# A change to a kernel

A Trainium2 kernel in Tile. Each change is traced through the code before it is run; then its result is given, and at the end why.

## The inputs

From the reference program:

~~~python
kernel_name = 'mk_gnn_resnorm_d1_gnn_160_9e9229'
def setup_inputs(seed: int = 0):
    np.random.seed(seed)
    _w = jnp.asarray
    def _rec_inputs():
        import jax
        import jax.numpy as jnp
        _gk = jax.random.key(seed)
        x = -1.686e-05 + 1 * jax.random.normal(jax.random.fold_in(_gk, 1), (50000, 160), jnp.float32)
        _s = jax.random.randint(jax.random.fold_in(_gk, 2), (800000,), 0, 50000, jnp.int32)
        _d = jax.random.randint(jax.random.fold_in(_gk, 3), (800000,), 0, 50000, jnp.int32)
        _loop = jnp.arange(50000, dtype=jnp.int32)
        src = jnp.concatenate([_s, _d, _loop])
        dst = jnp.concatenate([_d, _s, _loop])
        _o = jnp.argsort(dst, stable=True)
        src = src[_o]
        dst = dst[_o]
        edge_attr_4 = (-0.000107899 + 1.00008 * jax.random.normal(jax.random.fold_in(_gk, 11), (1650000, 4), jnp.float32))
        return x, src, dst, edge_attr_4
    x, src, dst, edge_attr_4 = _rec_inputs()
    def _L0_gnn_setup():
        import jax, jax.numpy as jnp
        import numpy as np
        N, E = (50000, 800000)
        MUL0, MUL1 = (64, 32)
        D = MUL0 + 3 * MUL1
        INV3 = float(1.0 / np.sqrt(3.0))
        INV6 = float(1.0 / np.sqrt(6.0))
        C0 = float(1.0 / np.sqrt(MUL0 + MUL1))
        C1 = float(np.sqrt(3.0 / (MUL0 + 2 * MUL1)))
        LIN_S = float(1.0 / np.sqrt(MUL0))
        LIN_V = float(1.0 / np.sqrt(MUL1))
        key = jax.random.key(seed)
        ks = jax.random.split(key, 10)
        x = jax.random.normal(ks[0], (N, D), dtype=jnp.float32)
        sh = jax.random.normal(ks[1], (E, 4), dtype=jnp.float32)
        edge_index = jax.random.randint(ks[2], (2, E), 0, N, dtype=jnp.int64)
        W1 = jax.random.normal(ks[3], (MUL0, MUL0), dtype=jnp.float32)
        W2 = jax.random.normal(ks[4], (MUL1, MUL0), dtype=jnp.float32)
        W3 = jax.random.normal(ks[5], (MUL0, MUL1), dtype=jnp.float32)
        W4 = jax.random.normal(ks[6], (MUL1, MUL1), dtype=jnp.float32)
        W5 = jax.random.normal(ks[7], (MUL1, MUL1), dtype=jnp.float32)
        Ws = jax.random.normal(ks[8], (MUL0, MUL0), dtype=jnp.float32)
        Wv = jax.random.normal(ks[9], (MUL1, MUL1), dtype=jnp.float32)
        return {'x': x, 'sh': sh, 'W1': W1, 'W2': W2, 'W3': W3, 'W4': W4, 'W5': W5, 'Ws': Ws, 'Wv': Wv, 'edge_index': edge_index}
    _L0_gnn_all = _L0_gnn_setup()
    _L0_gnn_in = {k: v for k, v in _L0_gnn_all.items() if k in ('W1', 'W2', 'W3', 'W4', 'W5', 'Ws', 'Wv', )}
    del _L0_gnn_all
    return {
        "x": x,
        "src": src,
        "dst": dst,
        "edge_attr_4": edge_attr_4,
        "L0_gnn_W1": _L0_gnn_in["W1"],
        "L0_gnn_W2": _L0_gnn_in["W2"],
        "L0_gnn_W3": _L0_gnn_in["W3"],
        "L0_gnn_W4": _L0_gnn_in["W4"],
        "L0_gnn_W5": _L0_gnn_in["W5"],
        "L0_gnn_Ws": _L0_gnn_in["Ws"],
        "L0_gnn_Wv": _L0_gnn_in["Wv"],
    }
~~~

## The kernel

This version passes the check below. Parts that the changes do not touch are left out, as marked.

~~~python
import math
from collections import deque
from contextlib import ExitStack
from functools import partial
import concourse.bass as bass
import concourse.tile as tile
from concourse import mybir
from concourse._compat import with_exitstack
from concourse.bass import ds
from concourse.masks import make_identity
F32 = mybir.dt.float32
I32 = mybir.dt.int32
BF16 = mybir.dt.bfloat16
U8 = mybir.dt.uint8
AF = mybir.ActivationFunctionType
ALU = mybir.AluOpType
AX = mybir.AxisListType
ET = mybir.EngineType
PSUM = bass.MemoryType.PSUM
LANDED = mybir.DependencyInfo(mybir.DependencyClass.Sync, mybir.DependencyReason.DATA)
P = 128
MUL0, MUL1 = 64, 32
D = MUL0 + 3 * MUL1
NK = 4
EPS = 1e-5
HALF = 0.5
# ... lines 27 to 30 left out
LIN_S = 1.0 / math.sqrt(MUL0)
LIN_V = 1.0 / math.sqrt(MUL1)
W = 32
QG = P // W
FB = P // NK
ND = D // FB
PG = 2
SG = 20
HEAD = 100
BP = 2
SB = 4
RP = 128
RS = 16
KM = 31
REST = 70
# ... lines 46 to 49 left out
    nb = n_nodes // nblk
    again = 9
    per_unit = P * n_nodes / n_edges
    group = max(g for g in range(1, 17)
                if g == 1 or (g + 0.2) * per_unit + 1 + 5 * math.sqrt(g * per_unit * per_unit / P) <= W)
# ... lines 55 to 59 left out
    rows = math.ceil((n_edges - eh) / row) + 2
# ... lines 61 to 65 left out
def tile_gnn_resnorm(ctx: ExitStack, tc: tile.TileContext, x, src, dst, attr, W1, W2, W3, W4, W5, Ws, Wv, out, n_edges):
    nc = tc.nc
    N = x.shape[0]
    NBLK, NB, GA, G, NU, NG, L, NH, NR, FAR = plan(N, n_edges)
    EH = NH * G * P
    degree = n_edges / N
    const = ctx.enter_context(tc.tile_pool(name="const", bufs=1))
    dram = ctx.enter_context(tc.tile_pool(name="dram", bufs=1, space=bass.MemoryType.DRAM))
    ident = const.tile([P, P], F32, name="ident")
    make_identity(nc, ident)
    eps_t = const.tile([P, 1], F32, name="eps_t")
    nc.gpsimd.memset(eps_t, EPS * HALF * HALF)
    slots = const.tile([P, P], F32, name="slots")
    nc.gpsimd.iota(slots, pattern=[[1, P]], base=0, channel_multiplier=0, allow_small_or_imprecise_dtypes=True)
    BWh = const.tile([D // 2, 2, NK, D], F32, name="BWh")
    BWk = const.tile([P, ND, D], F32, name="BWk")
    more = const.tile([1, 2], I32, name="more")
    src1 = src.rearrange("(e o) -> e o", o=1)
    xbytes = x.bitcast(U8).rearrange("n f -> (n f)")
    dst1 = dst.rearrange("(e o) -> e o", o=1)
    def weights(wp, psum):
        BS = wp.tile([MUL0, NK, D], F32, name="BS")
        BV = wp.tile([MUL1, 3, NK, D], F32, name="BV")
# ... lines 89 to 91 left out
        for name, w in (("W1", W1), ("W2", W2), ("W3", W3), ("W4", W4), ("W5", W5), ("Ws", Ws), ("Wv", Wv)):
            wsb[name] = wp.tile(list(w.shape), F32, name=name)
            nc.scalar.dma_start(wsb[name], w)
        def product(a, b):
            ra, ca = wsb[a].shape
            cb = wsb[b].shape[1]
            pt = psum.tile([ca, ra], F32, name="pt", tag="misc")
            nc.tensor.transpose(pt, wsb[a], ident[:ra, :ra])
            at = wp.tile([ca, ra], F32, name=f"{a}T")
            nc.vector.tensor_copy(at, pt)
            pp = psum.tile([ra, cb], F32, name="pp", tag="misc")
            nc.tensor.matmul(pp, at, wsb[b], start=True, stop=True)
            return pp
        def vec(rows, i):
            return rows[:, MUL0:D].rearrange("p (w i) -> p w i", i=3)[:, :, i]
        pp = product("W1", "Ws")
        nc.vector.tensor_scalar_mul(BS[:, 0, 0:MUL0], pp, C0 * LIN_S)
# ... lines 109 to 121 left out
        BVd = dram.tile([D, NK * D], F32, name="BVd")
# ... lines 123 to 128 left out
    def norm1(pool, ph, xt, n):
        y = pool.tile([P, D], F32, name="y")
        nc.vector.scalar_tensor_tensor(y[:n], ph, 0.0, xt, op0=ALU.max, op1=ALU.add)
        st = pool.tile([P, 6], F32, name="st")
        nc.vector.bn_stats(st[:n], y[:n])
        mv = pool.tile([P, 2], F32, name="mv")
        nc.vector.bn_aggr(mv[:n], st[:n])
        return y, mv
    def norm2(pool, mv, n):
        rstd = pool.tile([P, 1], F32, name="rstd")
        nc.scalar.activation(rstd[:n], mv[:n, 1:2], AF.Sqrt, bias=eps_t[:n])
        return rstd
    def norm3(o, y, mv, rstd, n):
        nc.vector.reciprocal(rstd[:n], rstd[:n])
        nc.vector.tensor_scalar(o[:n], y[:n], mv[:n, 0:1], rstd[:n], op0=ALU.subtract, op1=ALU.mult)
        return o
    def near(g):
        p = g * G * P
        return p / degree if p <= EH else EH / degree + (p - EH) / (degree - 1)
    nblocks = math.ceil(N / P)
    S = SB * P
    cuts = sorted({0, NH, NG} | {round(i * NG / 10 / SG) * SG for i in range(10)})
    parts = list(zip(cuts, cuts[1:]))
    offs = []
    for g0, g1 in parts:
        t = min((near(g) / N for g in range(g0, g1 + 1)), key=lambda t: abs(t - 0.5))
        offs.append(math.ceil(5 * math.sqrt(n_edges * max(0, t * (1 - t))) / (degree - 1) + 10))
    NSC = math.ceil(NG / SG)
    part_of = [next(i for i, (g0, g1) in enumerate(parts) if g0 <= s * SG < g1) for s in range(NSC)]
    off_of = [offs[i] for i in part_of]
    low = [max(math.floor(near(g)) - off_of[g // SG] - 1, 0) for g in range(NG)]
    low = [min(low[g:g + 2 * SG]) for g in range(NG)]
    high = [min(math.ceil(near(g)) + off_of[g // SG] + 1, N - 1) for g in range(NG)]
    seg_of = [n // S for n in low]
    NSEG = seg_of[-1] + 1
    assert seg_of == sorted(seg_of) and set(seg_of) == set(range(NSEG)) and NSEG * S >= nblocks * P
    TW = max(h - k * S for h, k in zip(high, seg_of)) + W
    first_of = [seg_of.index(k) for k in range(NSEG)]
    last_of = [max(g for g in range(NG) if low[g] < (b + 1) * P) for b in range(nblocks)]
    with tc.tile_pool(name="once", bufs=1) as once, tc.tile_pool(name="raw", bufs=2) as rawp, \
            tc.tile_pool(name="idx", bufs=2) as idxp, tc.tile_pool(name="rows", bufs=4) as rowp, \
            tc.tile_pool(name="ops", bufs=3) as op, tc.tile_pool(name="sums", bufs=3) as sump, \
            tc.tile_pool(name="ring", bufs=2) as ringp, tc.tile_pool(name="node", bufs=3) as np_, \
            tc.tile_pool(name="ahead", bufs=4) as aheadp, tc.tile_pool(name="outs", bufs=3) as outp, \
            tc.tile_pool(name="psC", bufs=1, space=PSUM) as psC, tc.tile_pool(name="psK", bufs=2, space=PSUM) as psK, \
            tc.tile_pool(name="psP", bufs=1, space=PSUM) as psP, tc.tile_pool(name="psA", bufs=3, space=PSUM) as psA, \
            tc.tile_pool(name="psM", bufs=1, space=PSUM) as psM, ExitStack() as later_pools:
        spotp, ownp = (later_pools.enter_context(tc.tile_pool(name=name, bufs=bufs))
                       for name, bufs in (("spot", 3), ("own", 2)))
        extremes = once.tile([P, 2, NSC], F32, name="extremes")
        count_ = once.tile([1, SG], F32, name="count")
        nc.gpsimd.iota(count_, pattern=[[1, SG]], base=0, channel_multiplier=0, allow_small_or_imprecise_dtypes=True)
        dev = once.tile([1, SG], F32, name="dev")
        nc.vector.memset(dev, 0.0)
        bank = psC.tile([P, 4, P], F32, name="bank")
        slotsP = bank[:, 0, :]
        nc.vector.tensor_copy(slotsP, slots)
        shareP, sumP = bank[:, 3, 64:64 + NK], bank[:, 3, 96:96 + BP * P // W]
        dq, loads = nc.sync, nc.scalar
        begun = []
        def load(s):
            q = loads if s else dq
            g0 = s * SG
            n = (min(NG, g0 + SG) - g0) * G
            if g0 >= NH:
                p0 = g0 * G * P - EH
                r6 = rawp.tile([P, P, 2 + NK], F32, name="r6")
                q.dma_start(r6[:n].rearrange("u p c -> u (p c)"),
                             edges[0, p0 * (2 + NK):(p0 + n * P) * (2 + NK)].rearrange("(u q) -> u q", u=n))
                return s, n, None, r6[:n, :, 0], r6[:n, :, 1], r6[:n, :, 2:]
            e = slice(g0 * G * P, (g0 * G + n) * P)
            ri = rawp.tile([P, 2, P], I32, name="ri")
            ra = rawp.tile([P, P, NK], F32, name="ra")
            q.dma_start(ri[:n, 0, :], src1[e].rearrange("(u p) o -> u (p o)", p=P))
            q.dma_start(ri[:n, 1, :], dst1[e].rearrange("(u p) o -> u (p o)", p=P))
            q.dma_start(ra[:n].rearrange("u p k -> u (p k)"), attr[e].rearrange("(u p) k -> u (p k)", p=P))
            return s, n, ri, None, None, ra[:n]
        def cast(loaded):
            s, n, ri, sf, df, af = loaded
            if ri is not None:
                rf = rawp.tile([P, 2, P], F32, name="rf")
                begun.append(nc.scalar.copy(rf[:n], ri[:n]))
                sf, df = rf[:n, 0, :], rf[:n, 1, :]
            return s, n, sf, df, af
        spot_of, spots_of, ring = {}, {}, {}
        def aim(s, ng, baseB):
            gs, off = slice(s * SG, s * SG + ng), off_of[s]
            g0, g1 = parts[part_of[s]]
            each = near(g0 + 1) - near(g0)
            center = idxp.tile([1, SG], I32, name="center")
            nc.vector.tensor_scalar(center, count_, each, near(g0) + (gs.start - g0) * each, op0=ALU.mult, op1=ALU.add)
            to = idxp.tile([1, SG], F32, name="to")
            nc.vector.scalar_tensor_tensor(to[:, :ng], center[:, :ng], float(-off), baseB[0:1, :ng], op0=ALU.add, op1=ALU.max)
            nc.vector.scalar_tensor_tensor(to[:, :ng], center[:, :ng], float(off), to[:, :ng], op0=ALU.add, op1=ALU.min)
            off_ = idxp.tile([1, SG], F32, name="off_")
            nc.vector.tensor_tensor(off_[:, :ng], baseB[0:1, :ng], to[:, :ng], op=ALU.not_equal)
            nc.vector.tensor_tensor(dev[:, :ng], dev[:, :ng], off_[:, :ng], op=ALU.add)
            spot = spotp.tile([1, SG], I32, name="spot")
            for k in sorted(set(seg_of[gs])):
                u = [g - gs.start for g in range(gs.start, gs.stop) if seg_of[g] == k]
                r = slice(u[0], u[-1] + 1)
                nc.vector.tensor_scalar(spot[:, r], to[:, r], float(-k * S), 0.0, op0=ALU.add, op1=ALU.max)
            spots_of[s] = spot
        def find(g):
            if g not in spot_of:
                s, u = g // SG, g % SG
                n = min(SG // 2, NG - g)
                _, v = nc.values_load_multi_w_load_instructions(
                    spots_of[s][0:1, u:u + n], engines=[ET.DVE], min_val=0, max_val=TW - W,
                    skip_runtime_bounds_check_because="held within bounds")
                for i in range(n):
                    k = seg_of[g + i]
                    spot_of[g + i] = nc.s_assert_within(v[i], low[g + i] - k * S, high[g + i] - k * S,
                                                        skip_runtime_bounds_check_because="held within bounds")
            return spot_of.pop(g)
        def place(cast_):
            s, n, sf, df, af = cast_
            ng = n // G
            first = idxp.tile([P, SG], F32, name="first")
            nc.vector.tensor_scalar(first[:n], starts[:n], df[:, 0:1], None, op0=ALU.mult)
            yield 1
            nc.tensor.matmul(bank[:, 3, :ng], ones[:n], first[:n, :ng], start=True, stop=True)
            baseB = idxp.tile([P, SG], F32, name="baseB")
            nc.vector.tensor_scalar(baseB[:, :ng], bank[:, 3, :ng], float(N - 1), None, op0=ALU.min)
            aim(s, ng, baseB)
            yield 1
            pi = bank[:, 1:3, :]
            nc.tensor.transpose(pi[:, 0, :n], sf, ident[:n, :n])
            nc.tensor.transpose(pi[:, 1, :n], df, ident[:n, :n])
            yield 1.5
            pk = psK.tile([P, NK, P], F32, name="pk")
            for k in range(NK):
                begun.append(nc.tensor.transpose(pk[:, k, :n], af[:, :, k], ident[:n, :n]))
                yield 0.75
            si = idxp.tile([P, P], I32, name="si")
            nc.vector.tensor_scalar(si[:, :n], pi[:, 0, :n], 0.0, float(N - 1), op0=ALU.max, op1=ALU.min)
            rel = idxp.tile([P, P], F32, name="rel")
            nc.vector.scalar_tensor_tensor(
                rel[:, :n].rearrange("p (g j) -> p g j", j=G), pi[:, 1, :n].rearrange("p (g j) -> p g j", j=G),
                float(N - 1), baseB[:, :ng].unsqueeze(2).to_broadcast([P, ng, G]),
                op0=ALU.min, op1=ALU.subtract)
            nc.vector.tensor_reduce(extremes[:, 0, s:s + 1], rel[:, :n], axis=AX.X, op=ALU.min)
            begun.append(nc.vector.tensor_reduce(extremes[:, 1, s:s + 1], rel[:, :n], axis=AX.X, op=ALU.max))
            placed[s] = si, rel, pk
        def gather(placed, u, n):
            xg = rowp.tile([P, PG * G, D], F32, name="xg")
            for j in range(n):
                nc.gpsimd.indirect_dma_start(
                    out=xg[:, j, :], out_offset=None, in_=x,
                    in_offset=bass.IndirectOffsetOnAxis(ap=placed[0][:, u + j:u + j + 1], axis=0))
            return [xg[:, j, :] for j in range(n)]
        def spread(placed, u, n):
            si, rel, pk = placed
            hot = op.tile([P, PG * G, W], F32, name="hot")
            nc.vector.tensor_tensor(hot[:, :n], slotsP[:, 0:W].unsqueeze(1).to_broadcast([P, n, W]),
                                    rel[:, u:u + n].unsqueeze(2).to_broadcast([P, n, W]), op=ALU.is_equal)
            ha = op.tile([P, PG * G, NK, W], F32, name="ha")
            nc.vector.tensor_tensor(ha[:, :n], hot[:, :n].unsqueeze(2).to_broadcast([P, n, NK, W]),
                                    pk[:, :, u:u + n].rearrange("p k u -> p u k").unsqueeze(3)
                                    .to_broadcast([P, n, NK, W]), op=ALU.mult)
            return ha
        written = {"misc": [], "ps": []}
        def fresh(kind):
            written[kind].append([])
        def wrote(kind, ins):
            ws = written[kind]
            for old in ws[-4] if kind == "ps" and len(ws) > 3 else []:
                tc.declare_no_dep(ins.ins, old, reason="its reader has waited for it")
            ws[-1].append(ins.ins)
            return ins
        def group_sums(p, rows, ha):
            ps = psA.tile([P, PG, D], F32, name="ps")
            fresh("ps")
            for j, xr in enumerate(rows):
                mm = nc.tensor.matmul(ps[:, j // G, :], ha[:, j].rearrange("p k w -> p (k w)"), xr,
                                      start=j % G == 0, stop=j % G == G - 1)
                if j % G == 0:
                    wrote("ps", mm)
                else:
                    written["ps"][-1].append(mm.ins)
                yield ps
        def turn_sums(p, ps):
            s, g, ng = pairs[p]
            at = sump.tile([P, PG, ND, W], F32, name="sums")
            nc.vector.transpose(at[:, :ng], ps[:, :ng].rearrange("p g (b f) -> p g b f", f=FB))
            for i in range(ng):
                k = seg_of[g + i]
                if k and g + i == first_of[k]:
# ... lines 317 to 320 left out
                here = ring[k][:, :, ds(find(g + i), W)]
                nc.vector.tensor_tensor(here, here, at[:, i], op=ALU.add)
        halves = ((0, L // 2), (L // 2, L))
        C = 2 + NK
        npacks = math.ceil(NR / RP)
        real = math.ceil((n_edges - EH) / L)
        LW = math.ceil(L / W) * W
        def row_start(r):
            lo, hi = (math.floor(r * L * (1 - 1 / degree)) - 2 * FAR - 2, math.ceil(r * L * (1 - 1 / degree)) + 2 * FAR + 2)
            return (max(lo, 0), hi if r else 0), (max(math.floor((EH + r * L) / degree) - FAR - 2, 0),
                                                  math.ceil((EH + r * L) / degree) + FAR + 2)
        edges = dram.tile([1, (row_start(NR - 1)[0][1] + L) * C], F32, name="edges")
        selves = dram.tile([1, (row_start(NR - 1)[1][1] + W) * NK], F32, name="selves")
        edge_bytes = edges.bitcast(U8).rearrange("o f -> (o f)")
        self_bytes = selves.bitcast(U8).rearrange("o f -> (o f)")
        rows_stored = [0]
        def row_table(tmp):
            NT = npacks * RP
            raw = tmp.tile([1, NT], I32, name="raw")
            at = tmp.tile([1, NT], F32, name="at")
            node = tmp.tile([1, NT], F32, name="node")
            nc.vector.memset(raw[:, NR:], 0)
            with nc.allow_non_contiguous_dma(reason="one number of each row"):
                dq.dma_start(raw[:, :NR], dst[EH:EH + NR * L].rearrange("(o r e) -> o r e", o=1, e=L)[:, :, 0])
            nz = math.ceil((row_start(0)[1][1] + W) / P)
            zeros = tmp.tile([P, nz * NK], F32, name="zeros")
            nc.vector.memset(zeros, 0.0)
            dq.dma_start(selves[0, 0:P * nz * NK].rearrange("(p f) -> p f", p=P), zeros)
            nc.gpsimd.iota(at, pattern=[[L, NT]], base=0, channel_multiplier=0, allow_small_or_imprecise_dtypes=True)
            most, least = math.ceil(EH / degree) + FAR, max(math.floor(EH / degree) - FAR, 0)
            nc.vector.tensor_scalar(node, raw, float(N), float(-most), op0=ALU.min, op1=ALU.add)
            nc.vector.scalar_tensor_tensor(node, at, 1 / degree, node, op0=ALU.mult, op1=ALU.min)
            nc.vector.tensor_scalar(node, node, float(most - least), None, op0=ALU.add)
            nc.vector.scalar_tensor_tensor(node, at, 1 / degree, node, op0=ALU.mult, op1=ALU.max)
            nc.vector.tensor_scalar(node, node, float(least), None, op0=ALU.add)
            nc.vector.tensor_copy(spots[:, :NT], node)
            nc.vector.tensor_copy(node, spots[:, :NT])
            nc.vector.scalar_tensor_tensor(at, at, node[:, 0:1], node, op0=ALU.add, op1=ALU.subtract)
            moved = raw.bitcast(F32)
            nc.vector.scalar_tensor_tensor(moved[:, :NR], raw[:, :NR], float(N), node[:, :NR],
                                           op0=ALU.min, op1=ALU.subtract)
            nc.vector.tensor_reduce(strayed[0:1, 0:1], moved[:, :NR], axis=AX.X, op=ALU.min)
            nc.vector.tensor_reduce(strayed[0:1, 1:2], moved[:, :NR], axis=AX.X, op=ALU.max)
            by_round = spots.rearrange("o (c j t i) -> o c j t i", c=npacks, j=RS, t=2)
            for t, (what, width) in enumerate(((at, C), (node, NK))):
                nc.vector.tensor_scalar(by_round[:, :, :, t, :],
                                        what.rearrange("o (c i j) -> o c j i", c=npacks, j=RS), float(4 * width), None,
                                        op0=ALU.mult)
        def pack(c):
# ... lines 370 to 374 left out
            def read():
                T["pri"] = pri = packp.tile([P, 2, L + 1], I32, name="pri")
                T["pra"] = pra = packp.tile([P, LW, NK], F32, name="pra")
                loads.dma_start(pri[:n, 0, :L], src1[e].rearrange("(r e) o -> r (e o)", e=L))
                loads.dma_start(pri[:n, 1, :L], dst1[e].rearrange("(r e) o -> r (e o)", e=L))
                loads.dma_start(pri[:n, 1, L:], dst1[e0 + L:e0 + L + n * L].rearrange("(r e) o -> r (e o)", e=L)[:, 0:1])
                loads.dma_start(pra[:n, :L].rearrange("r e k -> r (e k)"), attr[e].rearrange("(r e) k -> r (e k)", e=L))
            def begin():
                T["prow"] = rows = packp.tile([P, L + 1, C], F32, name="prow")
# ... lines 384 to 386 left out
                T["marks"] = psP.tile([P, 512], F32, name="marks")
                T["cum"] = packp.tile([P, L + 1], F32, name="cum")
                T["hit"] = packp.tile([P, L], F32, name="hit")
                T["mine"] = packp.tile([P, W, NK], F32, name="mine")
# ... lines 391 to 395 left out
            def count(h, a, e):
                rows, m, cum, hit = T["prow"], T["marks"][:n], T["cum"], T["hit"][:, a:e]
                q = slice(0, e - a)
                nc.scalar.copy(m[:, q], T["pri"][:n, 0, a:e])
                nc.vector.tensor_tensor(hit[:n, q], m[:, q], rows[:n, a:e, 1], op=ALU.is_equal)
                nc.vector.tensor_tensor(m[:, q], m[:, q], rows[:n, a + 1:e + 1, 1], op=ALU.not_equal)
                nc.vector.tensor_tensor(m[:, q], m[:, q], hit[:n, q], op=ALU.mult)
                nc.vector.tensor_tensor_scan(cum[:n, a + 1:e + 1], m[:, q], limit[:n].to_broadcast([n, e - a]),
                                             cum[:n, a:a + 1], op0=ALU.add, op1=ALU.min)
            def mark(h, a, e):
                rows, m, cum, far = T["prow"], T["marks"][:n], T["cum"], T["far"]
                q = slice(0, e - a)
                nc.vector.scalar_tensor_tensor(m[:, q], cum[:n, a:e], float(KM), m[:, q], op0=ALU.is_lt, op1=ALU.mult)
                nc.vector.scalar_tensor_tensor(far[:n, a:e], m[:, q], 0.0, cum[:n, a + 1:e + 1],
                                               op0=ALU.is_equal, op1=ALU.mult)
                nc.vector.tensor_tensor(m[:, q], m[:, q], cum[:n, a + 1:e + 1], op=ALU.mult)
            def examine(h, a, e):
                rows, m, wk = T["prow"], T["marks"][:n], T["hit"][:, a:e]
                q = slice(0, e - a)
                col = slice(2 * c + h, 2 * c + h + 1)
                nc.vector.scalar_tensor_tensor(wk[:n, q], rows[:n, a:e, 1], rows[:n, 0, 1:2], m[:, q],
                                               op0=ALU.subtract, op1=ALU.subtract)
                nc.vector.scalar_tensor_tensor(wk[:n, q], wk[:n, q], 1.0, m[:, q], op0=ALU.add, op1=ALU.mult)
                nc.vector.tensor_reduce(packed[:n, 0, col], wk[:n, q], axis=AX.X, op=ALU.min)
                nc.vector.tensor_reduce(packed[:n, 1, col], wk[:n, q], axis=AX.X, op=ALU.max)
            def aim(h, a, e):
                m, to = T["marks"][:n], T["hit"].bitcast(I32)[:n, a:e]
                q = slice(0, e - a)
                nc.vector.tensor_tensor(to, place_[:n, a:e], m[:, q], op=ALU.subtract)
                nc.vector.tensor_scalar(to, to, W - 1, W, op0=ALU.bitwise_and, op1=ALU.bitwise_or)
                nc.vector.scalar_tensor_tensor(to, m[:, q], 0.0, to, op0=ALU.is_gt, op1=ALU.mult)
            for h, (a, e_) in enumerate(halves):
                steps += [partial(f, h, a, e_) for f in (count, mark, examine, aim)]
            def close():
                rows, cum = T["prow"], T["cum"]
                nc.vector.scalar_tensor_tensor(counts[:n, 0, c:c + 1], cum[:n, L:L + 1], rows[:n, 0, 1:2], rows[:n, L, 1:2],
                                               op0=ALU.add, op1=ALU.subtract)
                f = max(0, min(n, real - 1 - r0))
                if f:
                    nc.vector.tensor_copy(counts[:f, 1, c:c + 1], cum[:f, L:L + 1])
            steps.append(close)
            def shift(b, far, what, last):
                d = 1 << b
                less, m = T["less"], T["marks"]
                mi = m[:n].bitcast(I32)
                for a, e in halves:
# ... lines 442 to 453 left out
                    yield
            def moves(far, what, all_):
                bits = KM.bit_length()
                for b in range(bits):
                    yield from shift(b, T[far].bitcast(I32), T[what], b == bits - 1 and not all_)
            def pick(a, e):
                m = T["marks"][:n, 0:e - a]
                nc.vector.tensor_scalar(m, T["hit"].bitcast(I32)[:n, a:e], float(W), None, op0=ALU.is_equal)
                pra = T["pra"][:n, a:e]
                nc.vector.tensor_tensor(pra, pra, m.unsqueeze(2).to_broadcast([n, e - a, NK]), op=ALU.mult)
            def collect():
                nc.vector.tensor_reduce(T["mine"][:n], T["pra"][:n].rearrange("p (m w) k -> p w k m", w=W),
                                        axis=AX.X, op=ALU.add)
            for far, what, all_ in (("hit", "pra", True), ("far", "prow", False)):
                g = moves(far, what, all_)
                steps += [partial(next, g, None)] * (4 * KM.bit_length() - (0 if all_ else 2))
                if all_:
                    steps += [partial(pick, a, e_) for a, e_ in halves] + [collect]
            steps += [None, None]
            steps += [None, None]
            def store(head, j):
                m = len(range(j, n, RS))
                if not m:
                    return
                ni = RP // RS
                i0 = (c * RS + j) * 2 * ni
# ... lines 480 to 483 left out
                for i in range(m):
                    p = j + i * RS
                    (lo, hi), (nlo, nhi) = row_start(r0 + p)
                    v = nc.s_assert_within(spot[i], lo * 4 * C, hi * 4 * C,
                                           skip_runtime_bounds_check_because="held within bounds")
                    put(edge_bytes, v, T["prow"][p:p + 1, :W if head else L, :])
                    if r0 + p < real:
                        v = nc.s_assert_within(spot[ni + i], nlo * 4 * NK, nhi * 4 * NK,
                                               skip_runtime_bounds_check_because="held within bounds")
                        put(self_bytes, v, T["mine"][p:p + 1, :W // 2 if head else W, :])
            def put(mem, at, what):
                size = 4 * what.shape[1] * what.shape[2]
                dq.dma_start(mem[ds(at, size)].rearrange("(o f) -> o f", o=1),
                             what.bitcast(U8).rearrange("p e c -> p (e c)"))
            def stored():
                rows_stored[0] = r0 + n
            for head, j in [(False, j) for j in range(RS)] + [(True, 0)]:
                steps += [partial(store, head, j), None]
            return steps + [stored] + [None] * REST
        def rows_of(b):
            nb = min(P, N - b * P)
            return nb, slice(b * P, b * P + nb)
        def together(b):
            bs = list(range(b // BP * BP, min(nblocks, b // BP * BP + BP)))
            return bs if all(rows_of(i)[0] == P for i in bs) else [b]
        def ahead(bs):
            nb = rows_of(bs[0])[0]
            n0, n1 = rows_of(bs[0])[1].start, rows_of(bs[-1])[1].stop
            xt = aheadp.tile([P, BP, D], F32, name="xt")
            loads.dma_start(xt[:nb, :len(bs)], x[n0:n1, :].rearrange("(h n) d -> n h d", h=len(bs)))
            return [(xt[:, h],) for h in range(len(bs))]
        def begin_segment(k):
            ring[k] = ringp.tile([P, ND, TW], F32, name="ring")
            own = own_blocks(k)
            end = min((own[-1][-1] + 1) * P, nblocks * P) - k * S if own else 0
            nc.vector.memset(ring[k][:, :, end:], 0.0)
        def own_blocks(k):
            if min((k + 1) * S, N) <= row_start(0)[1][0]:
                return []
            return [list(range(b, min(b + BP, nblocks))) for b in range(k * SB, min((k + 1) * SB, nblocks), BP)]
        def ask_own(k, bs, got, part):
            n0, n1 = rows_of(bs[0])[1].start, rows_of(bs[-1])[1].stop
            assert rows_stored[0] == NR or row_start(rows_stored[0])[1][0] >= n1
            n = n1 - n0
            nq = next(q for q in range(math.ceil(n / W), n + 1) if n % q == 0)
            m = n // nq
            assert nq <= BP * P // W
            if part == 0:
                xr = ownp.tile([P, BP * P // W, D], F32, name="xr")
                sa = ownp.tile([P, BP * P // W, NK], F32, name="sa")
# ... lines 534 to 537 left out
            xr, sa, _ = got
            r = slice(part * W, part * W + m)
            loads.dma_start(xr[r, :nq].rearrange("p q d -> p (q d)"), x[n0:n1, :].rearrange("(w q) d -> w (q d)", q=nq))
            shares = selves[0, n0 * NK:n1 * NK].rearrange("(w f) -> w f", w=m)
            if m < W:
                loads.dma_start(sa[r, :nq].rearrange("p q k -> p (q k)"), shares)
            elif part == 0:
                loads.dma_start(sa[:, :nq].rearrange("p q k -> p (q k)"),
                                shares.unsqueeze(0).to_broadcast([NK, W, nq * NK]))
        def set_own(k, bs, got):
            xr, sa, nq = got
            nc.vector.tensor_tensor(sa[:, :nq], sa[:, :nq], shareP.unsqueeze(1).to_broadcast([P, nq, NK]), op=ALU.mult)
            nc.vector.tensor_reduce(sumP[:, :nq], sa[:, :nq], axis=AX.X, op=ALU.add)
            nc.vector.tensor_tensor(xr[:, :nq], xr[:, :nq], sumP[:, :nq].unsqueeze(2).to_broadcast([P, nq, D]), op=ALU.mult)
            c0 = bs[0] * P - k * S
            c1 = (bs[-1] + 1) * P - k * S
            assert c0 + nq * W <= TW
            nc.vector.transpose(ring[k][:, :, c0:c0 + nq * W].rearrange("p b (w q) -> p q b w", q=nq),
                                xr[:, :nq].rearrange("p q (b f) -> p q b f", f=FB))
            if c0 + nq * W < c1:
                nc.vector.memset(ring[k][:, :, c0 + nq * W:c1], 0.0)
        def block(b, xt, ph):
            nb, row = rows_of(b)
            k, c0 = b // SB, b % SB * P
            for i in range(ND):
                wrote("misc", nc.tensor.matmul(ph[:nb], ring[k][:, i, c0:c0 + nb], BWk[:, i, :],
                                               start=i == 0, stop=i == ND - 1))
                yield 1
            return norm1(np_, ph[:nb], xt[:nb], nb)
        pairs = [(s, g, min(PG, NG - g, (s + 1) * SG - g)) for s in range(NSC)
                 for g in range(s * SG, min(NG, (s + 1) * SG), PG)]
        ones = once.tile([P, P], F32, name="ones")
        nc.vector.memset(ones, 1.0)
        starts = once.tile([P, SG], F32, name="starts")
        nc.gpsimd.iota(starts, pattern=[[G, SG]], base=0, channel_multiplier=-1, allow_small_or_imprecise_dtypes=True)
        nc.vector.tensor_scalar(starts, starts, 0.0, None, op0=ALU.is_equal)
        placed = {}
        for _ in place(cast(load(0))):
            pass
        first_ones = [begun[0].ins, begun[-2].ins, begun[-1].ins]
        strayed = once.tile([P, 2], F32, name="strayed")
        nc.vector.memset(strayed, 0.0)
        spots = once.tile([1, 2 * npacks * RP], I32, name="spots")
        limit = once.tile([P, 1], F32, name="limit")
        nc.vector.memset(limit, float(KM))
        quarter = once.tile([P, NK], F32, name="quarter")
        of_k = once.tile([P, NK], F32, name="of_k")
        nc.gpsimd.iota(quarter, pattern=[[-W, NK]], base=0, channel_multiplier=1, allow_small_or_imprecise_dtypes=True)
        nc.vector.tensor_scalar(of_k, quarter, 0.0, None, op0=ALU.is_ge)
        nc.vector.scalar_tensor_tensor(shareP, quarter, float(W), of_k, op0=ALU.is_lt, op1=ALU.mult)
        none = once.tile([P, 1], I32, name="none")
        nc.vector.memset(none, 0)
        packed = once.tile([P, 2, 2 * npacks], F32, name="packed")
        counts = once.tile([P, 2, npacks], F32, name="counts")
        nc.vector.memset(packed, 0.0)
        nc.vector.memset(counts[:, 0], 0.0)
        nc.vector.memset(counts[:, 1], float(W))
        place_ = once.tile([P, L], F32, name="place")
        later = {}
        tasks, credit = deque(), [0.0]
        def after_pair(p, f, *args):
            later.setdefault(p, []).append((f, args))
        def hand_over(p):
            for f, args in later.pop(p, []):
                tasks.append((f, args))
        def work(more_):
            credit[0] = min(credit[0] + more_, more_)
            while tasks and credit[0] > 0:
                if isinstance(tasks[0], tuple):
                    f, args = tasks[0]
                    tasks[0] = f(*args) or iter(())
                cost = next(tasks[0], None)
                if cost is None:
                    tasks.popleft()
                else:
                    credit[0] -= cost
        of_nodes, resid, rstds, outs, sums_of = {}, {}, {}, {}, {}
        def do_ahead(b):
            bs = together(b)
            if b == bs[0]:
                of_nodes.update(zip(bs, ahead(bs)))
        def do_block(b):
            bs = together(b)
            if b == bs[0]:
                sums_of[b] = psM.tile([P, BP, D], F32, name="phb", tag="misc")
                fresh("misc")
            resid[b] = yield from block(b, *of_nodes.pop(b), sums_of[bs[0]][:, b - bs[0]])
        def do_root(b):
            rstds[b] = norm2(np_, resid[b][1], rows_of(b)[0])
        def do_store(b):
            bs = together(b)
            if b == bs[0]:
                outs[b] = outp.tile([P, BP, D], F32, name="o")
            norm3(outs[bs[0]][:, b - bs[0]], *resid.pop(b), rstds.pop(b), rows_of(b)[0])
        def do_send(b):
            bs = together(b)
            if b == bs[-1]:
                n0, n1 = rows_of(bs[0])[1].start, rows_of(b)[1].stop
                loads.dma_start(out[n0:n1, :].rearrange("(h n) d -> n h d", h=len(bs)),
                             outs.pop(bs[0])[:rows_of(b)[0], :len(bs)])
        def do_cast(s):
            raws[s] = cast(raws[s])
        def do_place(s):
            yield from place(raws.pop(s))
        def flag(i, most):
            return nc.values_load(more[0:1, i:i + 1], min_val=0, max_val=most,
                                  skip_runtime_bounds_check_because="0 or the number of passes")
        def examine_all():
            checks = ((extremes[:, 0], ALU.min, 0.0, ALU.is_lt), (extremes[:, 1], ALU.max, W - 1.0, ALU.is_gt),
# ... lines 647 to 651 left out
            worst = once.tile([P, len(checks)], F32, name="worst")
            wrong = once.tile([P, len(checks)], F32, name="wrong")
            nc.vector.memset(wrong, 0.0)
            for i, (what, op, limit, cmp) in enumerate(checks):
                r = slice(0, what.shape[0])
                nc.vector.tensor_reduce(worst[r, i:i + 1], what, axis=AX.X, op=op)
                nc.vector.tensor_scalar(wrong[r, i:i + 1], worst[r, i:i + 1], float(limit), None, op0=cmp)
            bad = once.tile([P, 1], F32, name="bad")
            nc.vector.tensor_reduce(bad, wrong, axis=AX.X, op=ALU.max)
            pb = psM.tile([1, 1], F32, name="pb", tag="misc")
            fresh("misc")
            nc.tensor.matmul(pb, bad, ones[:, 0:1], start=True, stop=True)
            nc.vector.tensor_scalar(more[:, 0:1], pb, 1.0, None, op0=ALU.min)
            nc.vector.tensor_scalar(more[:, 1:2], pb, 1.0, float(NB), op0=ALU.min, op1=ALU.mult)
        def read_flags():
            flags.extend((flag(0, 1), flag(1, NB)))
        START = 2
# ... lines 669 to 672 left out
        for i in range(npacks):
            first = next(s for s in range(NH // SG, NSC)
                         if min(NG, (s + 1) * SG) * G * P - EH > row_start(i * RP)[0][0])
            own = next((k for k in range(NSEG) if min((k + 1) * S, N) > row_start(i * RP)[1][0] and own_blocks(k)), NSEG - 1)
            due.append(min((first - 1) * per - 1, first_of[own] // PG - 9))
            packs.append(pack(i))
# ... lines 679 to 695 left out
        for p, (s, g, ng) in enumerate(pairs):
# ... lines 697 to 725 left out
            if p == START - 2:
                with ExitStack() as behind, tc.tile_pool(name="begin", bufs=1) as beginp:
# ... lines 728 to 730 left out
            if p == START - 1:
                with ExitStack() as behind, tc.tile_pool(name="table", bufs=1) as tablep:
# ... lines 733 to 737 left out
                packp = later_pools.enter_context(tc.tile_pool(name="pack", bufs=1))
# ... lines 739 to 744 left out
    JU = NU // P
    mm_d = dram.tile([2, NU], F32, name="mm_d")
    tab_d = dram.tile([2, NB], I32, name="tab_d")
    tab = const.tile([1, 2, NB], I32, name="tab")
    base = const.tile([P, NB], F32, name="base")
    CB = math.ceil(NB / P)
    while NB % CB:
        CB += 1
    PB = NB // CB
    SEG = JU * max(s for s in range(1, 17) if P % s == 0)
    once_more, blocks = flags
    with tc.tile_pool(name="up", bufs=1) as up, tc.tile_pool(name="us", bufs=2) as us, tc.For_i(0, once_more, 1):
        nc.gpsimd.iota(base, pattern=[[NBLK, NB]], base=0, channel_multiplier=0, allow_small_or_imprecise_dtypes=True)
        dall = up.tile([P, JU, P], I32, name="dall")
        mm = up.tile([P, 2, JU], F32, name="mm")
# ... lines 760 to 763 left out
        lob = up.tile([PB, CB], F32, name="lob")
        hib = up.tile([PB, CB], F32, name="hib")
        nc.gpsimd.iota(lob, pattern=[[NBLK, CB]], base=0, channel_multiplier=NBLK * CB,
                       allow_small_or_imprecise_dtypes=True)
        nc.gpsimd.iota(hib, pattern=[[NBLK, CB]], base=NBLK, channel_multiplier=NBLK * CB,
                       allow_small_or_imprecise_dtypes=True)
        nseg = NU // SEG
        far = up.tile([PB, 2, CB, nseg], F32, name="far2")
        for s in range(nseg):
            seg = us.tile([PB, 2, SEG], F32, name="seg")
            nc.sync.dma_start(seg, mm_d[:, s * SEG:(s + 1) * SEG].unsqueeze(0).to_broadcast([PB, 2, SEG]))
            num = us.tile([PB, 2, SEG], F32, name="num")
# ... lines 776 to 779 left out
            for c in range(CB):
                hit = us.tile([PB, SEG], F32, name="hit")
                nc.vector.tensor_scalar(hit, seg[:, 1], lob[:, c:c + 1], None, op0=ALU.is_ge)
                nc.vector.scalar_tensor_tensor(hit, seg[:, 0], hib[:, c:c + 1], hit, op0=ALU.is_lt, op1=ALU.mult)
                at = us.tile([PB, 2, SEG], F32, name="at")
                nc.vector.tensor_mul(at, num, hit.unsqueeze(1).to_broadcast([PB, 2, SEG]))
                nc.vector.tensor_reduce(far[:, :, c, s], at, axis=AX.X, op=ALU.max)
        ends = up.tile([PB, 2, CB], F32, name="ends")
        nc.vector.tensor_reduce(ends, far, axis=AX.X, op=ALU.max)
        f = up.tile([PB, CB], F32, name="f")
        nc.vector.tensor_scalar(f, ends[:, 0], -1.0, float(NU), op0=ALU.mult, op1=ALU.add)
        nc.vector.tensor_tensor(f, f, ends[:, 1], op=ALU.min)
        ti = up.tile([PB, 2, CB], I32, name="ti")
# ... lines 793 to 796 left out
    def table(row, b):
        return nc.values_load(tab[0:1, row, ds(b, 1)], engines=mybir.ALL_ENGINES, min_val=0, max_val=NU - GA + 1,
                              skip_runtime_bounds_check_because="computed here, as a number of units")
    with tc.tile_pool(name="edges2", bufs=2) as ep, tc.tile_pool(name="ops2", bufs=2) as op, \
            tc.tile_pool(name="node2", bufs=1) as np_, tc.tile_pool(name="psA2", bufs=2, space=PSUM) as psA, \
            tc.tile_pool(name="psF2", bufs=1, space=PSUM) as psF:
        with tc.For_i(0, blocks, 1) as b:
            u0 = table(0, b)
            u1 = table(1, b)
            acc = np_.tile([NBLK, NK, D], F32, name="acc")
            nc.vector.memset(acc, 0.0)
            with tc.For_i(u0, u1, GA) as u:
                u = nc.s_assert_within(u, 0, NU - GA, skip_runtime_bounds_check_because="below u1")
                s_t = ep.tile([P, GA], I32, name="s_t")
                d_t = ep.tile([P, GA], I32, name="d_t")
                a_t = ep.tile([P, GA, NK], F32, name="a_t")
# ... lines 813 to 816 left out
                rel = ep.tile([P, GA], F32, name="rel2")
                nc.vector.tensor_scalar(rel, d_t, base[:, ds(b, 1)], None, op0=ALU.subtract)
                xg = op.tile([P, GA, D], F32, name="xg2")
# ... lines 820 to 823 left out
                hot = op.tile([P, GA, NBLK], F32, name="hotb")
                nc.vector.tensor_tensor(hot, slots[:, :NBLK].unsqueeze(1).to_broadcast([P, GA, NBLK]),
                                        rel.unsqueeze(2).to_broadcast([P, GA, NBLK]), op=ALU.is_equal)
                xa = op.tile([P, GA, NK, D], F32, name="xa")
                nc.vector.tensor_mul(xa, xg.unsqueeze(2).to_broadcast([P, GA, NK, D]),
                                     a_t.unsqueeze(3).to_broadcast([P, GA, NK, D]))
                ps = psA.tile([NBLK, 2, 512], F32, name="ps2")
# ... lines 831 to 837 left out
            for h in range(2):
                pt = psF.tile([D // 2, NK, P], F32, name="pt2")
                for k in range(NK):
                    nc.tensor.transpose(pt[:, k, :NBLK], acc[:, k, h * (D // 2):(h + 1) * (D // 2)], ident[:NBLK, :NBLK])
                at = np_.tile([D // 2, NK, NBLK], F32, name=f"ac{h}")
                nc.scalar.copy(at, pt[:, :, :NBLK])
                parts.append(at)
            ph = psF.tile([NBLK, D], F32, name="ph2")
# ... lines 846 to 851 left out
            xt = np_.tile([NBLK, D], F32, name="xt2")
            nc.scalar.dma_start(xt, x[row, :])
            y, mv = norm1(np_, ph, xt, NBLK)
            o = np_.tile([P, D], F32, name="o")
            norm3(o, y, mv, norm2(np_, mv, NBLK), NBLK)
            nc.scalar.dma_start(out[row, :], o[:NBLK])
_WEIGHTS = ["L0_gnn_W1", "L0_gnn_W2", "L0_gnn_W3", "L0_gnn_W4", "L0_gnn_W5", "L0_gnn_Ws", "L0_gnn_Wv"]
def kernel(**inputs):
# ... lines 860 to 863 left out
    src, dst, attr = (np.asarray(inputs[k]) for k in ("src", "dst", "edge_attr_4"))
# ... lines 865 to 875 left out
    args = [nc.dram_tensor(name, a.shape, mybir.dt.from_np(a.dtype), kind="ExternalInput").ap()
            for name, a in arrays.items()]
    out = nc.dram_tensor("out_0", x.shape, F32, kind="ExternalOutput").ap()
# ... lines 879 to 883 left out
~~~

## The check

Each version is built for the chip and then run in the instruction-level simulator with its race detector on. The run must end, and the outputs must be finite and agree with the reference within bounds. A version can fail by a data race, a semaphore race, a deadlock, NaN or inf, wrong values, a read of memory that it has not written, or a refusal by the build. The simulator fills memory that was never written with NaN and refuses most reads of bytes that still belong to an earlier tile. Tile gives a tile its slot at its first write; tiles of one tag take their slots in the order in which the code first writes them, while other ready work may be reordered; a deadlock over slots is found when the kernel is built.

## Change 1, to the kernel above

~~~diff
--- before.py
+++ after.py
@@ -186,30 +186,54 @@
         shareP, sumP = bank[:, 3, 64:64 + NK], bank[:, 3, 96:96 + BP * P // W]
         dq, loads = nc.sync, nc.scalar
         begun = []
+        raw = {}
+        for name, shape, t in (("ri", [P, 2, P // W, W], I32), ("fi", [P, 1], I32), ("ra", [P, P // W, W, NK], F32),
+                               ("r6", [P, P // W, W, 2 + NK], F32), ("fd", [P, 1], F32)):
+            raw[name] = [once.tile(shape, t, name=name) for _ in range(2)]
+            for it in raw[name]:
+                nc.vector.memset(it, 0)
         def load(s):
-            q = loads if s else dq
+            qs = [loads] * NK if s else [dq, loads] * (NK // 2)
             g0 = s * SG
-            n = (min(NG, g0 + SG) - g0) * G
+            ng = min(NG, g0 + SG) - g0
+            n = ng * G
+            nb = next(b for b in range(math.ceil(n / W), n + 1) if n % b == 0)
+            nl = n // nb
+            def fetch(to, what, c):
+                rows = what.rearrange("(l b q) -> l b q", l=nl, b=nb)
+                for i, q in enumerate(qs):
+                    q.dma_start(to(slice(i * W, i * W + nl)), rows[:, :, i * W * c:(i + 1) * W * c])
+            def fetch_first(to, what, at, c):
+                firsts = what.rearrange("(g q) -> g q", g=ng)[:, at:at + 1]
+                with nc.allow_non_contiguous_dma(reason="one number of each group"):
+                    for i, q in enumerate(qs):
+                        q.dma_start(to[i * W:i * W + ng], firsts)
             if g0 >= NH:
                 p0 = g0 * G * P - EH
-                r6 = rawp.tile([P, P, 2 + NK], F32, name="r6")
-                q.dma_start(r6[:n].rearrange("u p c -> u (p c)"),
-                             edges[0, p0 * (2 + NK):(p0 + n * P) * (2 + NK)].rearrange("(u q) -> u q", u=n))
-                return s, n, None, r6[:n, :, 0], r6[:n, :, 1], r6[:n, :, 2:]
+                r6 = raw["r6"][s % 2]
+                fd = raw["fd"][s % 2]
+                e = edges[0, p0 * (2 + NK):(p0 + n * P) * (2 + NK)]
+                fetch_first(fd, e, 1, 2 + NK)
+                fetch(lambda r: r6[r, :nb].rearrange("l b e c -> l b (e c)"), e, 2 + NK)
+                return s, n, nb, None, None, fd, r6[:, :nb, :, 0:2].rearrange("p b e c -> p c b e"), r6[:, :nb, :, 2:]
             e = slice(g0 * G * P, (g0 * G + n) * P)
-            ri = rawp.tile([P, 2, P], I32, name="ri")
-            ra = rawp.tile([P, P, NK], F32, name="ra")
-            q.dma_start(ri[:n, 0, :], src1[e].rearrange("(u p) o -> u (p o)", p=P))
-            q.dma_start(ri[:n, 1, :], dst1[e].rearrange("(u p) o -> u (p o)", p=P))
-            q.dma_start(ra[:n].rearrange("u p k -> u (p k)"), attr[e].rearrange("(u p) k -> u (p k)", p=P))
-            return s, n, ri, None, None, ra[:n]
+            ri = raw["ri"][s % 2]
+            ra = raw["ra"][s % 2]
+            fi = raw["fi"][s % 2]
+            fetch(lambda r: ri[r, 0, :nb], src1[e].rearrange("e o -> (e o)"), 1)
+            fetch(lambda r: ri[r, 1, :nb], dst1[e].rearrange("e o -> (e o)"), 1)
+            fetch_first(fi, dst1[e].rearrange("e o -> (e o)"), 0, 1)
+            fetch(lambda r: ra[r, :nb].rearrange("l b e k -> l b (e k)"), attr[e].rearrange("e k -> (e k)"), NK)
+            return s, n, nb, ri, fi, None, None, ra[:, :nb]
         def cast(loaded):
-            s, n, ri, sf, df, af = loaded
+            s, n, nb, ri, fi, fd, ef, af = loaded
             if ri is not None:
-                rf = rawp.tile([P, 2, P], F32, name="rf")
-                begun.append(nc.scalar.copy(rf[:n], ri[:n]))
-                sf, df = rf[:n, 0, :], rf[:n, 1, :]
-            return s, n, sf, df, af
+                rf = rawp.tile([P, 2, P // W, W], F32, name="rf")
+                fd = raw["fd"][s % 2]
+                nc.scalar.copy(fd, fi)
+                begun.append(nc.scalar.copy(rf[:, :, :nb], ri[:, :, :nb]))
+                ef = rf[:, :, :nb]
+            return s, n, nb, fd, ef, af
         spot_of, spots_of, ring = {}, {}, {}
         def aim(s, ng, baseB):
             gs, off = slice(s * SG, s * SG + ng), off_of[s]
@@ -242,24 +266,20 @@
                                                         skip_runtime_bounds_check_because="held within bounds")
             return spot_of.pop(g)
         def place(cast_):
-            s, n, sf, df, af = cast_
+            s, n, nb, fd, ef, af = cast_
             ng = n // G
-            first = idxp.tile([P, SG], F32, name="first")
-            nc.vector.tensor_scalar(first[:n], starts[:n], df[:, 0:1], None, op0=ALU.mult)
-            yield 1
-            nc.tensor.matmul(bank[:, 3, :ng], ones[:n], first[:n, :ng], start=True, stop=True)
-            baseB = idxp.tile([P, SG], F32, name="baseB")
-            nc.vector.tensor_scalar(baseB[:, :ng], bank[:, 3, :ng], float(N - 1), None, op0=ALU.min)
+            baseB = idxp.tile([P, W], F32, name="baseB")
+            nc.vector.transpose(baseB, fd.to_broadcast([P, W]))
+            nc.vector.tensor_scalar(baseB[:, :ng], baseB[:, :ng], float(N - 1), None, op0=ALU.min)
             aim(s, ng, baseB)
             yield 1
             pi = bank[:, 1:3, :]
-            nc.tensor.transpose(pi[:, 0, :n], sf, ident[:n, :n])
-            nc.tensor.transpose(pi[:, 1, :n], df, ident[:n, :n])
-            yield 1.5
+            nc.vector.transpose(pi[:, :, :nb * W].rearrange("p c (l b) -> p c b l", b=nb), ef)
+            yield 1
             pk = psK.tile([P, NK, P], F32, name="pk")
-            for k in range(NK):
-                begun.append(nc.tensor.transpose(pk[:, k, :n], af[:, :, k], ident[:n, :n]))
-                yield 0.75
+            begun.append(nc.vector.transpose(pk[:, :, :nb * W].rearrange("p k (l b) -> p k b l", b=nb),
+                                             af.rearrange("p b e k -> p k b e")))
+            yield 1
             si = idxp.tile([P, P], I32, name="si")
             nc.vector.tensor_scalar(si[:, :n], pi[:, 0, :n], 0.0, float(N - 1), op0=ALU.max, op1=ALU.min)
             rel = idxp.tile([P, P], F32, name="rel")
@@ -568,9 +588,6 @@
                  for g in range(s * SG, min(NG, (s + 1) * SG), PG)]
         ones = once.tile([P, P], F32, name="ones")
         nc.vector.memset(ones, 1.0)
-        starts = once.tile([P, SG], F32, name="starts")
-        nc.gpsimd.iota(starts, pattern=[[G, SG]], base=0, channel_multiplier=-1, allow_small_or_imprecise_dtypes=True)
-        nc.vector.tensor_scalar(starts, starts, 0.0, None, op0=ALU.is_equal)
         placed = {}
         for _ in place(cast(load(0))):
             pass
~~~

### Trace

**1. The diff, hunk by hunk.**
- New dict `raw`: for each of the names ri, fi, ra, r6 and fd, two tiles from `once` (bufs=1), each memset to 0.
- `load`: fills `raw[...][s % 2]` by strips of 32 partitions on the sync and scalar queues. `fetch_first` fills `fi` or `fd`.
- `cast`: `rf` gets a new shape, and `fd` is written from `fi`.
- `place`: the matmul and the TensorE transposes become `nc.vector.transpose` into `baseB`, `pi` (`bank`, slots 1 and 2) and `pk`. `first` goes.
- `starts` is removed.

**2. Sizes.** per_unit = 128·50000/1650000 = 3.88. For g=6: 6.2·3.88 + 1 + 5·sqrt(6·15.04/128) = 24.0 + 1 + 4.2 = 29.2, which fits 32. For g=7 the sum is 33.5, which does not. So G=6, and a full load has ng=20, n=120. `nb` is the first divisor from 4 up: 4, with nl=30.

Does the last load keep nb at most 4? 1650000/128 needs 12891 units, about 2149 groups, so ng=9, n=54, nb=2, nl=27. A remainder of 17 or 19 groups would give nb=6. Part of `plan` is left out, so NG is not certain, but the count from the edges gives no such remainder.

**3. Layout of the strips.** Unit u = l·nb + b. Strip i puts positions 32i..32i+31 of the unit on partition 32i+l, block b. The 32×32 transpose sends (32i+l, b, e) to partition 32i+e, column l of block b. The output view `"p c (l b) -> p c b l"` puts that at column l·4+b = u.
- First trip, u=0: l=0, b=0, column 0.
- Middle, u=61: l=15, b=1, column 61.
- Last, u=119: l=29, b=3, column 119.

Rows l=30 and 31 land in columns 120..127, beyond n, and read the memset zeros. In the short load, l≥27 gives columns 54..63, likewise unused. Input and output both have shape [P,2,4,32], and those of `pk` [P,4,4,32]. The mapping is right.

**4. baseB.** `nc.vector.transpose(baseB, fd.to_broadcast([P, W]))`: out[32i+e, l] = fd[32i+l]. `fetch_first` writes `to[i * W:i * W + ng]` for all four i, so every partition gets the first destination of group l. In the r6 case, offset 1 in a group of G·P·6 numbers is the destination of its first edge, as the old `df[:, 0:1]` selected through `starts`. `baseB` has 32 columns and 20 are read. The values agree.

**5. Engine legality.** VectorE may write PSUM in 4-byte dtypes, by the Trainium skill's page "PSUM — Partial Sum Buffer", and `pi` and `pk` are F32. Each transpose has one input, in SBUF. `bank` is 4·128·4 = 2048 bytes, one bank; `pk` likewise. The `rel` instruction still has just one PSUM tensor input, `pi`. The matmul into slot 3 is gone, so `shareP` and `sumP` lose a neighbour on another engine. `begun[0]`, `begun[-2]` and `begun[-1]` still exist: the copy, the pk transpose, the last reduce.

**6. Who owns the memory of the two copies?** The line is `raw[name] = [once.tile(shape, t, name=name) for _ in range(2)]`, in `tc.tile_pool(name="once", bufs=1)`. Both calls for "ri" carry the same name and no tag. Do they get one slot or two?

Tiles of one tag share the pool's `bufs` slots. That the tag follows the name is visible in the kernel. The weights loop makes `wsb[name] = wp.tile(list(w.shape), F32, name=name)` with a separate name for each live weight. The fallback makes `name=f"ac{h}"` in `np_` with bufs=1 because both are kept in `parts`. Nothing in the comprehension distinguishes the first tile from the second, so "ri" has two tiles and one slot.

**7. Run the slots.** Call them ri0 and ri1.
- `nc.vector.memset(it, 0)` on ri0 is its first write and takes the only "ri" slot.
- The memset on ri1 is its first write. It needs the slot, which is free only after ri0's release, and the release depends on every accessor of ri0.
- Accessors of ri0: its memset, load and cast for s=0, then s=2, s=4 and so on up to NH.
- Accessors of ri1: its memset, then s=1, s=3 and so on.

So ri1's memset waits for the load and cast of s=2 and later even batches. Can those go ahead of s=1 by reordering?

**8. Test the reordering.** `place` for s=2 writes `pi = bank[:, 1:3, :]`, a single tile, after the readers of the s=1 contents (`si` and `rel`). Those need the s=1 transpose, which needs `rf` cast from ri1. `rf` in `rawp` has bufs=2: s=2 can take s=0's slot, but the s=4 cast needs the slot after s=2, and s=3's `rf` must be first written before it, in the order of the code. s=3's `rf` is read from ri1.

ri1's memset therefore waits for the cast of s=4, that cast waits for s=3's `rf`, and that one waits for ri1's memset. This is a cycle.

**9. The same for the others.** "ra" has the same form: the pk transpose of s=2 reads ra0, and `psK` has bufs=2, so s=4's `pk` follows s=3's first write, which reads ra1. "fd" is accessed by every batch to the end, and `baseB` in `idxp` (bufs=2) ties even and odd batches in order. "r6" runs the same way over the later part, where `g0 >= NH`. "fi" feeds `fd`. Five tags each have two interleaved long-lived tiles in one slot.

**10. Could anything free ri0 earlier?** `s % 2` keeps the same tile object in use over all batches with `g0 < NH`, so its lifetime ends at the last even one of these. No line renews it by a fresh `tile()` call, as the old `rawp.tile(...)` in each `load` did with bufs=2. Nothing closes the suspicion.

**11. Other places.** `row_table` has its own local `raw`, so the new dict is not clobbered. The memsets cover rows that no DMA fills. Overwriting `raw` tiles by a later load is ordered by Tile's tracking of accesses.

**12. Weighing.** The data layout, engines and PSUM use hold. The pool use does not: a second tile of the same name in a bufs=1 pool waits for the release of a first that is still needed later. This holds on every schedule and is met while the kernel is built, before any value is computed. A bound problem from nb>4 is only a possibility, and the edge count speaks against it. The forecast is a deadlock over slots.

Verdict before the run: it deadlocks (chance of passing: 5 in 100).

### Result

The version deadlocked.

~~~text
DeadlockException: Deadlock detected!
Tile ri_131 (needed by I-133, InstMemset from kernel.py::194) is waiting for a slot of tag 'ri' (without tag= or offset=, a tile's tag is its name) of pool 'once' (bufs=1); all of that tag's slots are held by ri_130.
Tile fi_135 (needed by I-137, InstMemset from kernel.py::194) is waiting for a slot of tag 'fi' (without tag= or offset=, a tile's tag is its name) of pool 'once' (bufs=1); all of that tag's slots are held by fi_134.
Tile ra_139 (needed by I-141, InstMemset from kernel.py::194) is waiting for a slot of tag 'ra' (without tag= or offset=, a tile's tag is its name) of pool 'once' (bufs=1); all of that tag's slots are held by ra_138.
Tile r6_143 (needed by I-145, InstMemset from kernel.py::194) is waiting for a slot of tag 'r6' (without tag= or offset=, a tile's tag is its name) of pool 'once' (bufs=1); all of that tag's slots are held by r6_142.
Tile fd_147 (needed by I-149, InstMemset from kernel.py::194) is waiting for a slot of tag 'fd' (without tag= or offset=, a tile's tag is its name) of pool 'once' (bufs=1); all of that tag's slots are held by fd_146.
Tile xg_707 (needed by I-710, InstDMACopy from kernel.py::296) is waiting for a slot of tag 'xg' (without tag= or offset=, a tile's tag is its name) of pool 'rows' (bufs=4); all of that tag's slots are held by xg_367, xg_476, xg_555, xg_633.
If the tiles on a line above must be live at the same time, raise bufs= for their tag or give some of them another tag.
  line 896, in kernel: with tile.TileContext(nc) as tc:
~~~

## Trying a fix

Steps 6 and 7 found it: ri_130 holds the only 'ri' slot while ri_131 waits at line 194; fi, ra, r6 and fd repeat this. The xg_707 line is likely downstream. Both copies must live throughout, so each needs its own name, leaving other `once` tiles single.

~~~diff
--- before.py
+++ after.py
@@ -190,5 +190,5 @@
         for name, shape, t in (("ri", [P, 2, P // W, W], I32), ("fi", [P, 1], I32), ("ra", [P, P // W, W, NK], F32),
                                ("r6", [P, P // W, W, 2 + NK], F32), ("fd", [P, 1], F32)):
-            raw[name] = [once.tile(shape, t, name=name) for _ in range(2)]
+            raw[name] = [once.tile(shape, t, name=f"{name}{i}") for i in range(2)]
             for it in raw[name]:
                 nc.vector.memset(it, 0)
~~~

Ten names give ten tags, so no memset waits for a release. The space now doubles for these tiles, but `rawp` no longer holds two each of `ri`, `ra` and `r6`: the same 12288 bytes per partition move to `once`, and `starts` and `first` are gone. Remaining risks are a second cause behind the xg_707 line, or a fault in the strided transposes that only a run would show; both look less likely than a pass. Chance of passing: 82 in 100.

The patched version passed the check.

The run confirms that distinct names end the deadlock, and the xg_707 wait goes with the five others, which supports "likely downstream". It does not show how that wait arose. The try's "throughout" and "needs its own name" are too strong: after their memsets `ri`, `fi` and `ra` serve only the loads with `g0 < NH`, and by the message a second slot for each tag is another remedy. The patch cures the fault and gives up no part of the change; the printed code shows no other place to mend. The patched version was not run on a chip.

## Why change 1 failed

The rule comes from the message: "without tag= or offset=, a tile's tag is its name". Tiles of one tag share the pool's `bufs` slots, so two tiles that must be live at the same time need two tags or two slots.

Before the change, each `load` made a fresh `ri`, `ra` or `r6` in `rawp` with bufs=2, so no tile outlived its own batch.

On a chip. The build stops while the instructions are being ordered, so no program exists and nothing reaches a chip.

The trace in hindsight. Step 6 decided it, with steps 7 and 10.

Step 8 places the cycle too late. That s=2 can take the slot of s=0 is no way out: the `rf` of s=2 must be first written after that of s=1, which is cast from ri1. The cycle closes at s=2, not first at s=4. Step 9 places the cycle of "ra" at s=4 in the same way, but the `pk` of s=2 must already be first written after that of s=1, which reads ra1.

Step 2, "about 2149 groups, so ng=9", is unsupported: it divides all 1650000 edges, whereas `near` uses `(degree - 1)` past `EH`, so later groups hold no self edges. NG comes from `plan`, partly left out. The pass of the patched version supports only that nb stays within the 4 blocks of the tiles; the last ng stays unknown.

The layout of steps 3 and 4 and the legality in step 5 gain support from the patched version, in the simulator only.

To carry over. When a change makes several tiles in a comprehension or loop, count the tiles of one tag that must be live at the same time against the tag's `bufs`. If there are more of them than slots, give some another name or tag, or raise `bufs`.
